# A change to a kernel

A Trainium2 kernel in raw Bass. Each change is traced through the code before it is run; then its result is given, and at the end why.

## The inputs

From the reference program:

~~~python
kernel_name = 'mk_xattn_ffn_d1_seqx_r4_6bf2ae'
~~~

The reference program's inputs, by name, type and shape:

~~~text
x: float32 [32, 256, 256]
fside_BxSxS_0: float32 [32, 256, 256]
ctx_1024: float32 [32, 256, 256]
mask_Bx16xSxS_bk1: bool [32, 16, 256, 256]
L0_xattn_Wq: float32 [1024, 256]
L0_xattn_bq: float32 [1024]
L0_xattn_Wk: float32 [1024, 256]
L0_xattn_bk: float32 [1024]
L0_xattn_Wgk: float32 [1024, 256]
L0_xattn_bgk: float32 [1024]
L0_xattn_Wv: float32 [1024, 256]
L0_xattn_bv: float32 [1024]
L0_xattn_Wgv: float32 [1024, 256]
L0_xattn_bgv: float32 [1024]
L0_xattn_Wo: float32 [256, 1024]
L0_xattn_bo: float32 [256]
L0_ffn_kernel: bfloat16 [256, 256]
L0_ffn_input_scale: float32 [1]
L0_ffn_kernel_scale: float32 [1]
L0_ffn_bias: bfloat16 [256]
~~~

## The kernel

This version passes the check below. Parts that the changes do not touch are left out, as marked.

~~~python
from contextlib import ExitStack
import concourse.bass as bass
from concourse import mybir
F32 = mybir.dt.float32
F32R = mybir.dt.float32r
BF16 = mybir.dt.bfloat16
FP8E5 = mybir.dt.float8e5
U8 = mybir.dt.uint8
U32 = mybir.dt.uint32
ALU = mybir.AluOpType
ACT = mybir.ActivationFunctionType
AX_X = mybir.AxisListType.X
P = 128
B, S, D, H = 32, 256, 256, 16
DK = 64
NK = 2 * S
QT = S // P
DT = D // P
KT = NK // P
GH = 4
NG = H // GH
GW = GH * DK
SCORE_SCALE = -1.0 / DK ** 0.5
LN_EPS = 1e-5
MASK_WEIGHT = 2.0 ** 116
E4_MAGIC = 1.5 * 2.0 ** 20
E4_MIN_NORMAL = 2.0 ** -6
# ... lines 28 to 37 stand in the diff
PREV = ("wo_prev", "xq_prev", "ff_prev")
FIRST_PLACE = (0, "A")
def chunks_of(first, last):
    def kept(place, chunk):
        kind, group = chunk
        if first and kind in PREV:
            return False
        return not (last and (kind == "zt_next" or place[0] >= 12))
    return {place: PLACES[place] for place in SLOT_ORDER if place in PLACES and kept(place, PLACES[place])}
# ... lines 47 to 52 stand in the diff
    per = sum(kind in kinds for kind, _ in STEADY)
    head = sum(kind in kinds for kind, _ in PROLOGUE)
    if isinstance(b, int) and b == 0:
        return head
    return per * b + (head + sum(kind in kinds for kind, _ in FIRST) - per)
ALL_KINDS = KV + ZQ + PREV
TAIL_AT = count_before(B - 1, ALL_KINDS) + len(chunks_of(False, True))
TOTAL_CHUNKS = TAIL_AT + len(PREV)
KV_TURN = {chunk: i % 2 for i, chunk in enumerate(chunk for chunk in STEADY if chunk[0] in KV)}
class Chunks:
    def __init__(self, b, first=False, last=False):
        self.b, self.at = b, chunks_of(first, last)
        self.order = list(self.at)
    def before(self, place, kinds=ALL_KINDS):
        n = sum(self.at[p][0] in kinds for p in self.order[:self.order.index(place)])
        return count_before(self.b, kinds) + n
    def through(self, kind, group, kinds=ALL_KINDS):
        for p in self.order:
            if self.at[p] == (kind, group):
                return self.before(p, kinds) + 1
        raise KeyError(kind)
def xattn_ffn_kernel(nc, x, side_t, ctx_t, mask, wq_t, bq, wk_t, bk, wgk_t, bgk, wv_t, bv, wgv_t, bgv,
                     wo_t, bo, ffn_w, s_in, s_k, ffn_bias, out):
    with ExitStack() as ctx:
        def sb(name, shape, dt):
            return ctx.enter_context(nc.sbuf_tensor(name, shape, dt))
        def psum(name, shape, dt=F32):
            return ctx.enter_context(nc.psum_tensor(name, shape, dt))
        def sem(name):
            return ctx.enter_context(nc.semaphore(name))
        names = ["q", "k", "gk", "v", "gv"]
        w_hi = {n: sb(f"w{n}_hi", [P, DT, H * DK], F32R) for n in names}
# ... lines 85 to 92 stand in the diff
        scales = sb("scales", [P, 8], F32)
        ident = sb("ident", [P, P], F32)
        ident_bf = sb("ident_bf", [P, P], BF16)
        mask_weight = sb("mask_weight", [P, P], BF16)
        side_raw = sb("side_raw", [P, DT, S], F32)
        kv_hi = sb("kv_hi", [P, DT, NK], F32R)
        kv_lo = sb("kv_lo", [P, DT, NK], F32R)
        x_sb = sb("x_sb", [P, QT, D], F32)
        xbo = sb("xbo", [P, QT, D], F32)
        zt_hi = sb("zt_hi", [P, DT, S], F32R)
        zt_lo = sb("zt_lo", [P, DT, S], F32R)
        o_t = sb("o_t", [P, H // 2, S], F32)
# ... lines 105 to 107 left out
        z2 = sb("z2", [P, QT * D], BF16)
        xq = sb("xq", [P, QT * D], BF16)
        xq_t = z2[:].rearrange("p (t s) -> p t s", t=DT)
        f1 = xq[:].rearrange("p (t d) -> p t d", t=QT)
        stats = sb("stats", [P, 2, QT, 6], F32)
        mv = sb("mv", [P, 2, QT, 2], F32)
# ... lines 114 to 125 stand in the diff
        pt_hi = sb("pt_hi", [P, 2, KT, S], F32R)
        pt_lo = sb("pt_lo", [P, 2, KT, S], F32R)
# ... lines 128 to 130 left out
        o_lo = sb("o_lo", [DK, S], F32)
        ps_scores = psum("ps_scores", [P, 2, QT, NK])
        ps_pt = psum("ps_pt", [P, 2, 2, S])
        ps_o = psum("ps_o", [P, 512])
        ps_misc = psum("ps_misc", [P, 512])
# ... lines 136 to 138 left out
        consts_loaded = sem("consts_loaded")
# ... lines 140 to 145 left out
        zeros_done = sem("zeros_done")
# ... lines 147 to 153 left out
        o_full = sem("o_full")
        misc_full = sem("misc_full")
# ... lines 156 to 161 stand in the diff
        pthi_done = sem("pthi_done")
        ptlo_done = sem("ptlo_done")
# ... lines 164 to 169 left out
        kv_split = sem("kv_split")
        xbo_done = sem("xbo_done")
# ... lines 172 to 182 left out
        quant_chain = sem("quant_chain")
        xq_done = sem("xq_done")
# ... lines 185 to 190 stand in the diff
        block = ctx.enter_context(nc.Block())
        waits_passed = {e: sem(f"waits_passed_{e}") for e in ("sp", "pool", "dve")}
        def wait_apart(engine, name, semaphore, value):
            engine.wait_ge(semaphore, value)
            engine.sem_inc(waits_passed[name], 1)
        @block.sync
        def _(sp):
            def load_mask(b, n):
                if not (isinstance(b, int) and b == 0 and n < 2):
                    wait_apart(sp, "sp", scores_done, H * b + GH * (n - 1))
                src = one(mask, b).rearrange("o p n -> (o p) n")
                sp.dma_start(mask_sb[:, n % 2, :],
                             src[:, n * GH * QT * S:(n + 1) * GH * QT * S]).then_inc(mask_loaded[n % 2], 16)
            def one(ap, b):
                return ap[b:b + 1] if isinstance(b, int) else ap[bass.ds(b, 1)]
            def load_x(b):
                sp.dma_start(x_sb[:], one(x, b).rearrange("o (t p) d -> p (o t) d", p=P)).then_inc(x_loaded, 16)
            def load_side(b):
                sp.dma_start(side_raw[:],
                             one(side_t, b).rearrange("o (t p) k -> p (o t) k", p=P)).then_inc(side_loaded, 16)
            def load_ctx(b):
                sp.dma_start(scr_b[:].rearrange("p (t k) -> p t k", t=DT),
                             one(ctx_t, b).rearrange("o (t p) k -> p (o t) k", p=P)).then_inc(ctx_loaded, 16)
            def load_weight(i):
                n = names[i]
                if i >= 2:
# ... lines 217 to 222 stand in the diff
            load_side(0)
            load_ctx(0)
            load_mask(0, 0)
            load_mask(0, 1)
# ... lines 227 to 253 stand in the diff
            batch(B - 1, last=True)
            store(B - 1)
            sp.wait_ge(out_stored, 16 * B)
        @block.gpsimd
        def _(pool):
            for dst, src in (
# ... lines 260 to 262 left out
                (bo_rows[:], bo.rearrange("(o n) -> o n", o=1).broadcast_to([P, D])),
                (fb_rows[:], ffn_bias.rearrange("(o n) -> o n", o=1).broadcast_to([P, D])),
# ... lines 265 to 274 stand in the diff
            nc.gpsimd.memset(ident[:], 0.0).then_inc(ident_zero, 1)
            pool.wait_ge(ident_zero, 1)
            nc.gpsimd.affine_select(out=ident[:], in_=ident[:], compare_op=ALU.not_equal, fill=1.0, base=0,
                                    pattern=[[-1, P]], channel_multiplier=1).then_inc(ident_done, 1)
            def rstd_of(which, mv_ready, var_ready, rstd_ready, n):
                wait_apart(pool, "pool", mv_ready, QT * n)
                nc.gpsimd.tensor_scalar(var_eps[:, which, :], mv[:, which, :, 1], 1.0, LN_EPS,
                                        ALU.mult, ALU.add).then_inc(var_ready, 1)
# ... lines 283 to 285 left out
            def split_rows(n, part):
                loaded = (side_loaded, ctx_loaded)[part]
                raw = (side_raw[:], scr_b[:].rearrange("p (t k) -> p t k", t=DT))[part]
                keys = slice(part * S, (part + 1) * S)
                wait_apart(pool, "pool", loaded, 16 * n)
                nc.gpsimd.tensor_scalar(kv_hi[:, :, keys], raw, 1.0, 0.0, ALU.mult, ALU.add).then_inc(kvhi_done, 1)
                pool.wait_ge(kvhi_done, 2 * (n - 1) + part + 1)
                nc.gpsimd.tensor_tensor(kv_lo[:, :, keys], raw, kv_hi[:, :, keys].bitcast(F32),
                                        ALU.subtract).then_inc(kv_split, 1)
            def copy_x(b):
                pool.wait_ge(z_done, QT * (b + 1))
# ... lines 297 to 313 stand in the diff
            def norm(g):
                wait_apart(pool, "pool", recip_done, g + 1)
                for t in range(QT):
                    nc.gpsimd.tensor_scalar(probs[:, slot_of(g), t, :], probs[:, slot_of(g), t, :],
                                            recips[:, slot_of(g), t:t + 1], 1.0,
                                            ALU.mult, ALU.mult).then_inc(norm_done, 1)
            def scale_quant_in(b):
                wait_apart(pool, "pool", z2_done, QT * (b + 1))
                nc.gpsimd.tensor_scalar(scr_a[:], z2[:], rs_in_col, 1.0, ALU.mult, ALU.mult).then_inc(v_done, 1)
            def finish(b, ff_freed):
                pool.wait_ge(misc_free, ff_freed)
                for t in range(QT):
                    nc.gpsimd.tensor_tensor(f1[:, t, :], f1[:, t, :], fb_rows[:], ALU.add).then_inc(f2_done, 1)
                pool.wait_ge(f2_done, QT * (b + 1))
                nc.gpsimd.tensor_tensor(y[:], y[:], f1[:], ALU.add).then_inc(out_done, 1)
            rstd_of(1, mv_x, var_x, rstd_x, 1)
            split_rows(1, 0)
# ... lines 331 to 337 stand in the diff
            def batch(b, first=False, last=False):
# ... lines 339 to 345 stand in the diff
                        slot[0] = (h + 1) % 2
                        norm(H * b + h + 1)
                    split_at((h, "A"))
# ... lines 349 to 358 left out
                    if h == 10 and not last:
                        pool.wait_ge(misc_full, Chunks(b, first, last).through("v1", 3))
# ... lines 361 to 365 left out
            with pool.Fori(1, B - 1) as b:
                batch(b)
            batch(B - 1, last=True)
            rstd_of(0, mv_y, var_y, rstd_y, B)
            scale_quant_in(B - 1)
            finish(B - 1, TOTAL_CHUNKS)
# ... lines 372 to 383 stand in the diff
                start = c.before(place)
                pe.wait_ge(misc_free, start)
                if kind == "q":
                    pe.wait_ge(zq_ready, c.before(place, ZQ))
                if kind == "k0" and n == 0:
                    pe.wait_ge(kv_split, 2 * (c.b + 2))
                run_chunk(kind, n, c.b).then_inc(misc_full, 1)
            def run_chunk(kind, n, b):
                if kind == "q":
                    for p in range(GH // 2):
                        cols = slice((n * GH // 2 + p) * P, (n * GH // 2 + p + 1) * P)
# ... lines 395 to 397 left out
                elif kind in ("k0", "k1"):
                    p = n * GH // 2 + int(kind[1])
                    cols = slice(p * P, (p + 1) * P)
                    for w, keys in (("k", slice(0, S)), ("gk", slice(S, NK))):
                        last = split_product(ps_misc[:, keys],
                                             lambda t: w_hi[w][:, t, cols], lambda t: w_lo[w][:, t, cols],
                                             lambda t: kv_hi[:, t, keys], lambda t: kv_lo[:, t, keys])
                elif kind in ("v0", "v1"):
                    half = int(kind[1])
                    w = ("v", "gv")[half]
                    cols = slice(n * GW, (n + 1) * GW)
# ... lines 409 to 417 stand in the diff
                elif kind == "wo_prev":
                    pe.wait_ge(wo_loaded, 16)
                    pe.wait_ge(o_done, H * b)
                    for t in range(QT):
                        for p in range(H // 2):
                            last = mm(ps_misc[:, t * D:(t + 1) * D], o_t[:, p, t * P:(t + 1) * P], wo_sb[:, p, :],
                                      start=(p == 0), stop=(p == H // 2 - 1))
                elif kind == "xq_prev":
                    pe.wait_ge(xq_done, b)
                    dst = ps_misc[:, 0:256].bitcast(BF16)
# ... lines 428 to 437 left out
            def transpose_z():
                for t in range(DT):
                    for q in range(QT):
                        last = nc.tensor.transpose(ps_misc[:, t * S + q * P:t * S + (q + 1) * P],
                                                   scr_a[:, q * D + t * P:q * D + (t + 1) * P], ident[:])
                return last
            def scores(h, g, free=True):
                n, i = h // GH, h % GH
                if free:
                    pe.wait_ge(exp_done, QT * (g - 1))
# ... lines 448 to 458 stand in the diff
            def transposes(h, g, first=False):
                pe.wait_ge(norm_done, QT * (g + 1))
# ... lines 461 to 469 left out
            def outputs(h, g, first=False):
# ... lines 471 to 473 left out
                n, i = h // GH, h % GH
                for kt in range(KT):
                    for pt in (pt_hi, pt_lo):
                        last = mm(ps_o[:, 0:S], v_hl[:, n % 2, kt, i, :], pt[:, h % 2, kt, :],
                                  start=(kt == 0 and pt is pt_hi), stop=(kt == KT - 1 and pt is pt_lo))
                last.then_inc(o_full, 1)
# ... lines 480 to 486 stand in the diff
                if kind == "q":
                    pe.wait_ge(zq_ready, 1)
                if kind == "k0":
                    pe.wait_ge(kv_split, 2)
# ... lines 491 to 496 stand in the diff
            def batch(b, first=False, last=False):
                c = Chunks(b, first, last)
                def do(place):
                    if place in c.at:
                        chunk(c, place)
                for h in range(H):
                    g = H * b + h
                    ahead = h + 2
                    if not (last and ahead >= H):
                        nxt = ahead // GH % NG
                        if ahead % GH == 0:
# ... lines 508 to 520 stand in the diff
                    if not (first and h == 0):
                        if (h - 1) % GH == 0:
                            n = (h - 1) // GH
                            if n > 0:
                                pe.wait_ge(kv_ready, c.through("v1", n, KV))
                        outputs((h - 1) % H, g - 1, first and h == 1)
                    do((h, "B"))
            batch(0, first=True)
            with pe.Fori(1, B - 1) as b:
                batch(b)
            batch(B - 1, last=True)
            outputs(H - 1, H * B - 1)
            for j, kind in enumerate(PREV):
                pe.wait_ge(misc_free, TAIL_AT + j)
# ... lines 535 to 547 stand in the diff
                        bias = qk_bias[:, 0, n * 2 + j:n * 2 + j + 1]
                    else:
                        p = n * 2 + int(kind[1])
                        bias = qk_bias[:, 1 + j, p:p + 1]
                    last = nc.scalar.activation(dst[:, j * S:(j + 1) * S], ps_misc[:, j * S:(j + 1) * S],
# ... lines 553 to 558 stand in the diff
                        act.wait_ge(kv_ready, kv_before - 1)
                    copy_out(kind, n).then_inc(misc_free, 1)
                elif kind in ZQ:
                    if not (early and zq_before < 1):
                        act.wait_ge(zq_ready, zq_before)
                    copy_out(kind, n).then_inc(misc_free, 1)
                elif kind == "xq_prev":
                    nc.scalar.copy(xq_t[:].rearrange("p t s -> p (t s)"),
                                   ps_misc[:, 0:256].bitcast(BF16)).then_inc(misc_free, 1)
                elif kind == "ff_prev":
                    nc.scalar.activation(f1[:].rearrange("p t d -> p (t d)"), ps_misc[:], ACT.Copy,
                                         scale=ss_col).then_inc(misc_free, 1)
            def exps(h, g, free=True):
# ... lines 572 to 574 left out
                for t in range(QT):
                    nc.scalar.activation(probs[:, h % 2, t, :], ps_scores[:, h % 2, t, :], ACT.Exp,
                                         bias=neg_max[:, h % 2, t:t + 1], scale=-1.0,
# ... lines 578 to 584 left out
            def o_los(g, first=False):
# ... lines 586 to 588 left out
                nc.scalar.copy(o_lo[:], ps_o[DK:P, 0:S]).then_inc(olo_done, 1)
# ... lines 590 to 619 left out
        def _(dve):
            V = nc.vector
            def e4m3fn(v, t, dst, n, halves=(0, 1)):
# ... lines 623 to 626 left out
                if 0 in halves:
                    step(1, V.tensor_scalar(t.bitcast(U32), v.bitcast(U32), 0x7F800000, None, ALU.bitwise_and))
                    step(2, V.tensor_scalar(t, t, E4_MIN_NORMAL, E4_MAGIC, ALU.max, ALU.mult))
                    step(3, V.tensor_tensor(v, v, t, ALU.add))
                if 1 not in halves:
                    return None
                step(4, V.tensor_tensor(v, v, t, ALU.subtract))
# ... lines 634 to 651 stand in the diff
                last.then_inc(zq_ready, 1)
            def moments(which, src, bn_ready, mv_ready, n):
                for t in range(QT):
                    V.bn_stats(stats[:, which, t, :], src[:, t, :]).then_inc(bn_ready, 1)
                for t in range(QT):
                    wait_apart(dve, "dve", bn_ready, QT * (n - 1) + t + 1)
                    V.bn_aggr(mv[:, which, t, :], stats[:, which, t, :]).then_inc(mv_ready, 1)
            def normalise(which, dst, src, done):
# ... lines 660 to 668 stand in the diff
                    if not (isinstance(b, int) and b == 1):
                        dve.wait_ge(out_stored, 16 * (b - 1))
                    V.tensor_tensor(y[:].rearrange("p t d -> p (t d)"), ps_misc[:],
                                    xbo[:].rearrange("p t d -> p (t d)"), ALU.add).then_inc(misc_free, 1)
                    dve.wait_ge(misc_free, before + 1)
                    moments(0, y, bn_y, mv_y, b)
            def mins(h, g):
                dve.wait_ge(scores_done, g + 1)
                V.tensor_reduce(neg_max[:, h % 2, :], ps_scores[:, h % 2, :, :], AX_X, ALU.min).then_inc(min_done, 1)
            def recip(h, g):
                dve.wait_ge(exp_done, QT * (g + 1))
                V.reciprocal(recips[:, h % 2, :], sums[:, h % 2, :]).then_inc(recip_done, 1)
            def pt_los(h, g):
                for k in range(2):
                    dve.wait_ge(pthi_done, 2 * g + k + 1)
                    V.tensor_tensor(pt_lo[:, h % 2, 2 * k:2 * k + 2, :], ps_pt[:, k, :, :],
                                    pt_hi[:, h % 2, 2 * k:2 * k + 2, :].bitcast(F32),
                                    ALU.subtract).then_inc(ptlo_done, 1)
            def o_adds(h, g):
                dve.wait_ge(olo_done, g + 1)
                e = h % 2
                V.tensor_tensor(o_t[e * DK:(e + 1) * DK, h // 2, :], ps_o[0:DK, 0:S], o_lo[:],
# ... lines 691 to 729 stand in the diff
            e4m3fn(v_w, t_w, ffn_q[:].rearrange("p t n -> p (t n)"), 1).then_inc(consts_done, 1)
            def split_weight(i):
# ... lines 732 to 734 left out
                hi = w_hi[n][:].rearrange("p t n -> p (t n)")
                dve.wait_ge(w_loaded[i % 2], 16 * (i // 2 + 1))
                V.tensor_scalar(hi, raw, scale, None, ALU.mult).then_inc(w_hi_done, 1)
                dve.wait_ge(w_hi_done, i + 1)
                V.scalar_tensor_tensor(out=w_lo[n][:].rearrange("p t n -> p (t n)"), in0=raw, scalar=scale,
                                       in1=hi.bitcast(F32), op0=ALU.mult, op1=ALU.subtract).then_inc(w_split, 1)
            split_chunk("zt_next", 0, 1, 0)
# ... lines 742 to 747 stand in the diff
            def quantise(b, half):
                if half == 0:
                    dve.wait_ge(v_done, b)
                last = e4m3fn(scr_a[:], scr_b[:], xq[:], b + 1, (half,))
                if half == 1:
                    last.then_inc(xq_done, 1)
            def normalise_y(b):
                dve.wait_ge(rstd_y, b)
                normalise(0, z2, y, z2_done)
            def batch(b, first=False, last=False):
# ... lines 758 to 764 stand in the diff
                        o_adds((h - 2) % H, g - 2)
                    if not (last and h == H - 1):
                        recip((h + 1) % H, g + 1)
                    if not (last and h >= H - 2):
                        mins((h + 2) % H, g + 2)
                    do((h, "A"))
                    pt_los(h, g)
                    do((h, "B"))
# ... lines 773 to 783 left out
            with dve.Fori(1, B - 1) as b:
                batch(b)
# ... lines 786 to 792 stand in the diff
def kernel(**inputs):
    import numpy as np
# ... lines 795 to 798 left out
    m = a["mask_Bx16xSxS_bk1"].reshape(B, H, QT, P, S).transpose(0, 3, 1, 2, 4).reshape(B, P, H * QT * S)
    def columns(name):
        return w[name].reshape(-1, P).T
    arrays = {
# ... lines 803 to 807 left out
        "wv_t": w["Wv"].T, "bv": w["bv"], "wgv_t": w["Wgv"].T, "bgv": w["bgv"], "wo_t": w["Wo"].T, "bo": w["bo"],
        "ffn_w": a["L0_ffn_kernel"], "s_in": a["L0_ffn_input_scale"], "s_k": a["L0_ffn_kernel_scale"],
        "ffn_bias": a["L0_ffn_bias"],
# ... lines 811 to 817 stand in the diff
    xattn_ffn_kernel(nc, *args)
    r = run_bass_kernel_spmd(nc, [arrays], core_ids=[0])
    return r.results[0]["out_dram"]
~~~

## The check

Each version is built for the chip and then run in the instruction-level simulator with its race detector on. The run must end, and the outputs must be finite and agree with the reference within bounds. A version can fail by a data race, a semaphore race, a deadlock, NaN or inf, wrong values, a read of memory that it has not written, or a refusal by the build. The simulator fills memory that was never written with NaN and refuses most reads of bytes that still belong to an earlier tile.

## Change 1, to the kernel above

~~~diff
--- before.py
+++ after.py
@@ -28,10 +28,10 @@
 E4_OVERFLOW = 1.69e33
 PLACES = {
     (1, "A"): ("wo_prev", 0), (6, "B"): ("xq_prev", 0), (7, "B"): ("ff_prev", 0), (11, "A"): ("zt_next", 0),
-    (0, "A"): ("q", 1), (0, "B"): ("k0", 1), (2, "A"): ("k1", 1), (2, "B"): ("v0", 1), (3, "A"): ("v1", 1),
-    (4, "A"): ("q", 2), (4, "B"): ("k0", 2), (5, "A"): ("k1", 2), (6, "A"): ("v0", 2), (7, "A"): ("v1", 2),
-    (8, "A"): ("q", 3), (8, "B"): ("k0", 3), (9, "A"): ("k1", 3), (9, "B"): ("v0", 3), (10, "A"): ("v1", 3),
-    (12, "A"): ("q", 0), (12, "B"): ("k0", 0), (13, "A"): ("k1", 0), (14, "A"): ("v0", 0), (15, "A"): ("v1", 0),
+    (0, "A"): ("k0", 1), (0, "B"): ("q", 1), (2, "A"): ("k1", 1), (2, "B"): ("v0", 1), (3, "A"): ("v1", 1),
+    (4, "A"): ("k0", 2), (4, "B"): ("q", 2), (5, "A"): ("k1", 2), (6, "A"): ("v0", 2), (7, "A"): ("v1", 2),
+    (8, "A"): ("k0", 3), (8, "B"): ("q", 3), (9, "A"): ("k1", 3), (9, "B"): ("v0", 3), (10, "A"): ("v1", 3),
+    (12, "A"): ("k0", 0), (12, "B"): ("q", 0), (13, "A"): ("k1", 0), (14, "A"): ("v0", 0), (15, "A"): ("v1", 0),
 }
 SLOT_ORDER = [(h, place) for h in range(H) for place in "AB"]
 PROLOGUE = [("zt_next", 0), ("q", 0), ("k0", 0), ("k1", 0), ("v0", 0), ("v1", 0)]
@@ -47,6 +47,8 @@
 FIRST = list(chunks_of(True, False).values())
 STEADY = list(chunks_of(False, False).values())
 KV = ("k0", "k1", "v0", "v1")
+K_KINDS = ("k0", "k1")
+V_KINDS = ("v0", "v1")
 ZQ = ("zt_next", "q")
 assert (H - 1, "B") not in PLACES
 def count_before(b, kinds):
@@ -85,8 +87,7 @@
         w_lo = {n: sb(f"w{n}_lo", [P, DT, H * DK], F32R) for n in names}
         wo_sb = sb("wo_sb", [P, H * DK // P, D], F32)
         ffn_q = sb("ffn_q", [P, DT, D], BF16)
-        vbias = sb("vbias", [P, 2, H * DK], BF16)
-        vbias_ones = sb("vbias_ones", [P, P], BF16)
+        v_bias = sb("v_bias", [P, 2, H * DK], F32)
         qk_bias = sb("qk_bias", [P, 3, H * DK // P], F32)
         bo_rows = sb("bo_rows", [P, D], F32)
         fb_rows = sb("fb_rows", [P, D], BF16)
@@ -114,12 +115,12 @@
         var_eps = sb("var_eps", [P, 2, QT], F32)
         rstd = sb("rstd", [P, 2, QT], F32)
         minus_half = sb("minus_half", [P, QT], F32)
-        q_hi = sb("q_hi", [P, 2, GH, S], F32R)
+        q_hh = sb("q_hh", [P, 2, GH, S], F32R)
         q_lo = sb("q_lo", [P, 2, GH, S], F32R)
-        k_hi = sb("k_hi", [P, 2, GH // 2, NK], F32R)
-        k_lo = sb("k_lo", [P, 2, GH // 2, NK], F32R)
+        k_hl = sb("k_hl", [P, 2, GH, NK], F32R)
         v_hl = sb("v_hl", [P, 2, KT, GH, 2 * DK], F32R)
         mask_sb = sb("mask_sb", [P, 2, GH * QT * S], U8)
+        k_split = sb("k_split", [P, 2, NK], F32R)
         kv_out = sb("kv_out", [P, 2, 512], F32)
         zq_out = sb("zq_out", [P, 512], F32)
         probs = sb("probs", [P, 2, QT, NK], F32)
@@ -156,6 +157,7 @@
         misc_free = sem("misc_free")
         kv_hi_part = sem("kv_hi_part")
         kv_ready = sem("kv_ready")
+        k_placed = sem("k_placed")
         zq_hi_part = sem("zq_hi_part")
         zq_ready = sem("zq_ready")
         exp_done = sem("exp_done")
@@ -185,6 +187,7 @@
         f2_done = sem("f2_done")
         out_done = sem("out_done")
         QUANT_STEPS = 5
+        K_PLACES = 16 * 4
         w_src = {"q": wq_t, "k": wk_t, "gk": wgk_t, "v": wv_t, "gv": wgv_t}
         stage = [probs[:].rearrange("p a b c -> p (a b c)"), o_t[:].rearrange("p a b -> p (a b)")]
         s_in_col, s_k_col, rs_in_col, rs_k_col, ss_col = (scales[:, i:i + 1] for i in range(5))
@@ -217,6 +220,13 @@
                     sp.wait_ge(w_split, i - 1)
                 sp.dma_start(stage[i % 2].rearrange("p (t n) -> p t n", t=DT),
                              w_src[n].rearrange("(t p) n -> p t n", p=P)).then_inc(w_loaded[i % 2], 16)
+            def place_keys(kind, n, kv_through):
+                wait_apart(sp, "sp", kv_ready, kv_through)
+                for e in range(2):
+                    k = k_hl[:, n % 2, 2 * int(kind[1]) + e, :]
+                    own, other = slice(e * DK, (e + 1) * DK), slice((1 - e) * DK, (2 - e) * DK)
+                    sp.dma_start(k[own].bitcast(F32), k_split[own, 0, :].bitcast(F32)).then_inc(k_placed, 16)
+                    sp.dma_start(k[other].bitcast(F32), k_split[own, 1, :].bitcast(F32)).then_inc(k_placed, 16)
             load_x(0)
             load_weight(0)
             load_weight(1)
@@ -227,27 +237,38 @@
             sp.dma_start(wo_sb[:], wo_t.rearrange("(t p) n -> p t n", p=P)).then_inc(wo_loaded, 16)
             for i in range(2, len(names)):
                 load_weight(i)
+            place_keys("k0", 0, 1)
+            place_keys("k1", 0, 2)
             def store(b):
                 wait_apart(sp, "sp", out_done, b + 1)
                 sp.dma_start(one(out, b).rearrange("o (t p) d -> p (o t) d", p=P), y[:]).then_inc(out_stored, 16)
             def batch(b, first=False, last=False):
-                if not first:
-                    load_mask(b, 1)
-                if not last:
-                    wait_apart(sp, "sp", kv_split, 2 * (b + 1))
-                    load_side(b + 1)
-                load_mask(b, 2)
-                if not last:
-                    wait_apart(sp, "sp", xbo_done, b + 1)
-                    load_x(b + 1)
-                    if not first:
-                        wait_apart(sp, "sp", xq_done, b)
-                    load_ctx(b + 1)
-                load_mask(b, 3)
-                if not first:
-                    store(b - 1)
-                if not last:
-                    load_mask(b + 1, 0)
+                c = Chunks(b, first, last)
+                for h in range(H):
+                    if h == 0:
+                        if not first:
+                            load_mask(b, 1)
+                        if not last:
+                            wait_apart(sp, "sp", kv_split, 2 * (b + 1))
+                            load_side(b + 1)
+                    if h == 2:
+                        load_mask(b, 2)
+                    if h == 3 and not last:
+                        wait_apart(sp, "sp", xbo_done, b + 1)
+                        load_x(b + 1)
+                    if h == 6:
+                        if not last:
+                            if not first:
+                                wait_apart(sp, "sp", xq_done, b)
+                            load_ctx(b + 1)
+                        load_mask(b, 3)
+                    if h == 9 and not first:
+                        store(b - 1)
+                    if h == 10 and not last:
+                        load_mask(b + 1, 0)
+                    kind, n = c.at.get((h, "A"), ("", 0))
+                    if kind in K_KINDS:
+                        place_keys(kind, n, c.before((h, "A"), KV) + 1)
             batch(0, first=True)
             with sp.Fori(1, B - 1) as b:
                 batch(b)
@@ -265,10 +286,8 @@
                 (s_in_col, s_in.rearrange("(o n) -> o n", o=1).broadcast_to([P, 1])),
                 (s_k_col, s_k.rearrange("(o n) -> o n", o=1).broadcast_to([P, 1])),
                 (xq[:].rearrange("p (t n) -> p t n", t=DT), ffn_w.rearrange("(t p) n -> p t n", p=P)),
-                (y[0:1, :, :].rearrange("p a b -> p (a b)"), bv[0:512].rearrange("(o n) -> o n", o=1)),
-                (xbo[0:1, :, :].rearrange("p a b -> p (a b)"), bv[512:1024].rearrange("(o n) -> o n", o=1)),
-                (y[32:33, :, :].rearrange("p a b -> p (a b)"), bgv[0:512].rearrange("(o n) -> o n", o=1)),
-                (xbo[32:33, :, :].rearrange("p a b -> p (a b)"), bgv[512:1024].rearrange("(o n) -> o n", o=1)),
+                (v_bias[:, 0, :], bv.rearrange("(o n) -> o n", o=1).broadcast_to([P, H * DK])),
+                (v_bias[:, 1, :], bgv.rearrange("(o n) -> o n", o=1).broadcast_to([P, H * DK])),
             ):
                 nc.gpsimd.dma_start(dst, src).then_inc(consts_loaded, 16)
             nc.gpsimd.memset(minus_half[:], -0.5)
@@ -297,17 +316,19 @@
                 for t in range(QT):
                     i = nc.gpsimd.tensor_tensor(xbo[:, t, :], x_sb[:, t, :], bo_rows[:], ALU.add)
                 i.then_inc(xbo_done, 1)
-            def split_chunk(kind, n, copied, before):
+            def split_chunk(kind, n, copied, before, k_before):
                 src = kv_out[:, KV_TURN[kind, n], :]
                 r = n % 2
-                if kind in ("k0", "k1"):
-                    hi, lo = k_hi[:, r, int(kind[1]), :], k_lo[:, r, int(kind[1]), :]
+                if kind in K_KINDS:
+                    hi, lo = k_split[:, 0, :], k_split[:, 1, :]
                 else:
                     half = int(kind[1])
                     v = v_hl[:, r, 2 * half:2 * half + 2, :, :].rearrange("p k h d -> p (k h) d")
                     src = src.rearrange("p (k d) -> p k d", d=DK)
                     hi, lo = v[:, :, 0:DK], v[:, :, DK:2 * DK]
                 wait_apart(pool, "pool", misc_free, copied)
+                if kind in K_KINDS and not (isinstance(k_before, int) and k_before == 0):
+                    wait_apart(pool, "pool", k_placed, K_PLACES * k_before)
                 nc.gpsimd.tensor_scalar(hi, src, 1.0, 0.0, ALU.mult, ALU.add).then_inc(kv_hi_part, 1)
                 pool.wait_ge(kv_hi_part, before + 1)
                 nc.gpsimd.tensor_tensor(lo, src, hi.bitcast(F32), ALU.subtract).then_inc(kv_ready, 1)
@@ -331,7 +352,7 @@
             split_rows(1, 1)
             pool.wait_ge(consts_done, 1)
             for j, (kind, n) in enumerate(PROLOGUE[2:]):
-                split_chunk(kind, n, j + 3, j)
+                split_chunk(kind, n, j + 3, j, j)
             slot = [0]
             def slot_of(g):
                 return slot[0]
@@ -339,7 +360,7 @@
                 c = Chunks(b, first, last)
                 def split_at(place):
                     if c.at.get(place, ("",))[0] in KV:
-                        split_chunk(*c.at[place], c.before(place) + 1, c.before(place, KV))
+                        split_chunk(*c.at[place], c.before(place) + 1, c.before(place, KV), c.before(place, K_KINDS))
                 for h in range(H):
                     split_at((h - 1, "B"))
                     if not (last and h == H - 1):
@@ -372,12 +393,12 @@
         @block.tensor
         def _(pe):
             mm = nc.tensor.matmul
-            def split_product(dst, a_hi, a_lo, b_hi, b_lo, more=False):
+            def split_product(dst, a_hi, a_lo, b_hi, b_lo):
                 n = 0
                 for t in range(DT):
                     for a, c in ((a_hi, b_hi), (a_lo, b_hi), (a_hi, b_lo)):
                         n += 1
-                        last = mm(dst, a(t), c(t), start=(n == 1), stop=(n == 3 * DT and not more))
+                        last = mm(dst, a(t), c(t), start=(n == 1), stop=(n == 3 * DT))
                 return last
             def chunk(c, place, first=False):
                 kind, n = c.at[place]
@@ -409,9 +430,8 @@
                     for i in range(2):
                         keys = slice((2 * half + i) * P, (2 * half + i + 1) * P)
                         dst = ps_misc[:, i * GW:(i + 1) * GW]
-                        split_product(dst, lambda t: kv_hi[:, t, keys], lambda t: kv_lo[:, t, keys],
-                                      lambda t: w_hi[w][:, t, cols], lambda t: w_lo[w][:, t, cols], more=True)
-                        last = mm(dst, vbias_ones[:], vbias[:, half, cols], start=False, stop=True)
+                        last = split_product(dst, lambda t: kv_hi[:, t, keys], lambda t: kv_lo[:, t, keys],
+                                             lambda t: w_hi[w][:, t, cols], lambda t: w_lo[w][:, t, cols])
                 elif kind == "zt_next":
                     pe.wait_ge(z_done, QT * (b + 2))
                     last = transpose_z()
@@ -448,11 +468,8 @@
                 for t in range(QT):
                     dst = ps_scores[:, h % 2, t, :]
                     rows = slice(t * P, (t + 1) * P)
-                    qh, ql = q_hi[:, n % 2, i, rows], q_lo[:, n % 2, i, rows]
-                    kh, kl = k_hi[:, n % 2, i // 2, :], k_lo[:, n % 2, i // 2, :]
-                    mm(dst, qh, kh, start=True, stop=False)
-                    mm(dst, qh, kl, start=False, stop=False)
-                    mm(dst, ql, kh, start=False, stop=False)
+                    mm(dst, q_hh[:, n % 2, i, rows], k_hl[:, n % 2, i, :], start=True, stop=False)
+                    mm(dst, q_lo[:, n % 2, i, rows], k_hl[:, n % 2, i, :], start=False, stop=False)
                     m = mask_sb[:, n % 2, (i * QT + t) * S:(i * QT + t + 1) * S].bitcast(FP8E5)
                     last = mm(dst[:, 0:S], mask_weight[:], m, start=False, stop=True)
                 last.then_inc(scores_done, 1)
@@ -480,7 +497,7 @@
             pe.wait_ge(consts_done, 1)
             pe.wait_ge(z_done, QT)
             transpose_z().then_inc(misc_full, 1)
-            pe.wait_ge(zeros_done, 2)
+            pe.wait_ge(zeros_done, 1)
             for j, (kind, n) in enumerate(PROLOGUE[1:]):
                 pe.wait_ge(misc_free, j + 1)
                 pe.wait_ge(w_split, {"q": 1, "k0": 3, "k1": 3, "v0": 4, "v1": 5}[kind])
@@ -491,6 +508,7 @@
                 run_chunk(kind, n, 0).then_inc(misc_full, 1)
             pe.wait_ge(zq_ready, 2)
             pe.wait_ge(kv_ready, 4)
+            pe.wait_ge(k_placed, K_PLACES * 2)
             pe.wait_ge(mask_loaded[0], 16)
             scores(0, 0, free=False)
             scores(1, 1, free=False)
@@ -508,13 +526,13 @@
                             bb = b + ahead // H
                             pe.wait_ge(mask_loaded[nxt % 2], 16 * (2 * bb + nxt // 2 + 1))
                             pe.wait_ge(zq_ready, c.through("q", nxt, ZQ))
-                            pe.wait_ge(kv_ready, c.through("k0", nxt, KV))
+                            pe.wait_ge(k_placed, K_PLACES * c.through("k0", nxt, K_KINDS))
                         if ahead % GH == 2:
                             if ahead == 2:
                                 if not first:
-                                    pe.wait_ge(kv_ready, c.before(FIRST_PLACE, KV))
+                                    pe.wait_ge(k_placed, K_PLACES * count_before(b, K_KINDS))
                             else:
-                                pe.wait_ge(kv_ready, c.through("k1", nxt, KV))
+                                pe.wait_ge(k_placed, K_PLACES * c.through("k1", nxt, K_KINDS))
                         scores(ahead % H, g + 2)
                     do((h, "A"))
                     transposes(h, g, first and h == 0)
@@ -535,13 +553,12 @@
                 run_chunk(kind, 0, B).then_inc(misc_full, 1)
         @block.scalar
         def _(act):
-            act.wait_ge(zeros_done, 2)
             def copy_out(kind, n):
                 if kind in KV:
                     dst = kv_out[:, KV_TURN.get((kind, n)), :]
                 else:
                     dst = zq_out[:]
-                if kind in ("v0", "v1", "zt_next"):
+                if kind == "zt_next":
                     return nc.scalar.copy(dst, ps_misc[:])
                 for j in range(2):
                     if kind == "q":
@@ -553,6 +570,8 @@
                                                 ACT.Identity, bias=bias)
                 return last
             def chunk(kind, n, before, kv_before, zq_before, b, early=False):
+                if kind in V_KINDS:
+                    return
                 act.wait_ge(misc_full, before + 1)
                 if kind in KV:
                     if not (early and kv_before < 2):
@@ -634,18 +653,24 @@
                 step(5, V.scalar_tensor_tensor(out=t, in0=v, scalar=E4_OVERFLOW, in1=v, op0=ALU.mult, op1=ALU.mult))
                 return V.scalar_tensor_tensor(out=dst, in0=t, scalar=0.0, in1=v, op0=ALU.mult, op1=ALU.add)
             def split_chunk(kind, n, copied, before):
+                twice = []
                 if kind == "q":
-                    heads = q_hi[:, n % 2].rearrange("p (a e) s -> p e a s", e=2), \
-                        q_lo[:, n % 2].rearrange("p (a e) s -> p e a s", e=2)
+                    hh = q_hh[:, n % 2].rearrange("p (a e) s -> p e a s", e=2)
+                    ql = q_lo[:, n % 2].rearrange("p (a e) s -> p e a s", e=2)
                     src = zq_out[:].rearrange("p (a s) -> p a s", s=S)
-                    parts = [(heads[0][e * DK:(e + 1) * DK, e], heads[1][e * DK:(e + 1) * DK, e],
-                              src[e * DK:(e + 1) * DK]) for e in range(2)]
+                    parts = []
+                    for e in range(2):
+                        own, other = slice(e * DK, (e + 1) * DK), slice((1 - e) * DK, (2 - e) * DK)
+                        parts.append((hh[own, e], ql[own, e], src[own]))
+                        twice.append((hh[other, e], src[own]))
                 else:
                     parts = [(zt_hi[:].rearrange("p t s -> p (t s)"), zt_lo[:].rearrange("p t s -> p (t s)"), zq_out[:])]
                 dve.wait_ge(misc_free, copied)
                 for hi, _, src in parts:
                     last = V.tensor_copy(hi, src)
                 last.then_inc(zq_hi_part, 1)
+                for hi, src in twice:
+                    V.tensor_copy(hi, src)
                 dve.wait_ge(zq_hi_part, before + 1)
                 for hi, lo, src in parts:
                     last = V.tensor_tensor(lo, src, hi.bitcast(F32), ALU.subtract)
@@ -660,9 +685,18 @@
                 for t in range(QT):
                     V.tensor_scalar(dst[:, t * D:(t + 1) * D], src[:, t, :], mv[:, which, t, 0:1],
                                     rstd[:, which, t:t + 1], ALU.subtract, ALU.mult).then_inc(done, 1)
-            def chunk(kind, n, before, zq_before, b):
+            def copy_values(kind, n, before, kv_before):
+                cols = slice(n * GW, (n + 1) * GW)
+                dve.wait_ge(misc_full, before + 1)
+                dve.wait_ge(kv_ready, kv_before - 1)
+                bias = v_bias[:, int(kind[1]):int(kind[1]) + 1, cols].broadcast_to([P, 2, GW])
+                V.tensor_tensor(kv_out[:, KV_TURN[kind, n], :].rearrange("p (k c) -> p k c", c=GW),
+                                ps_misc[:].rearrange("p (k c) -> p k c", c=GW), bias, ALU.add).then_inc(misc_free, 1)
+            def chunk(kind, n, before, zq_before, kv_before, b):
                 if kind in ZQ:
                     split_chunk(kind, n, before + 1, zq_before)
+                elif kind in V_KINDS:
+                    copy_values(kind, n, before, kv_before)
                 elif kind == "wo_prev":
                     dve.wait_ge(misc_full, before + 1)
                     dve.wait_ge(xbo_done, b)
@@ -691,39 +725,21 @@
                                 ALU.add).then_inc(o_done, 1)
             dve.wait_ge(x_loaded, 16)
             moments(1, x_sb, bn_x, mv_x, 1)
-            V.memzero(q_hi[:].rearrange("p a b c -> p (a b c)").bitcast(F32)).then_inc(zeros_done, 1)
             V.memzero(q_lo[:].rearrange("p a b c -> p (a b c)").bitcast(F32)).then_inc(zeros_done, 1)
             dve.wait_ge(rstd_x, 1)
             normalise(1, scr_a, x_sb, z_done)
             dve.wait_ge(ident_done, 1)
             V.tensor_copy(ident_bf[:], ident[:])
             V.tensor_scalar(mask_weight[:], ident[:], MASK_WEIGHT, None, ALU.mult).then_inc(prep_chain, 1)
-            dve.wait_ge(consts_loaded, 16 * 12)
+            dve.wait_ge(consts_loaded, 16 * 10)
             chain = [1]
             def link(ins):
                 chain[0] += 1
                 ins.then_inc(prep_chain, 1)
                 dve.wait_ge(prep_chain, chain[0])
-            link(V.memset(vbias[:], 0.0))
-            link(V.memset(vbias_ones[:], 0.0))
-            for row in (0, 32, 64):
-                link(V.memset(vbias_ones[row:row + 1, :], 1.0))
             link(V.tensor_scalar(qk_bias[:, 0, :], qk_bias[:, 0, :], SCORE_SCALE, None, ALU.mult))
             link(V.reciprocal(scales[:, 2:4], scales[:, 0:2]))
             link(V.tensor_tensor(ss_col, s_in_col, s_k_col, ALU.mult))
-            for half in range(2):
-                for i, src in enumerate((y, xbo)):
-                    row = src[half * 32:half * 32 + 1, :, :].rearrange("p a b -> p (a b)")
-                    cols = slice(i * 512, (i + 1) * 512)
-                    rest = ps_o[half * 32:half * 32 + 1, :]
-                    part = z2[half * 32:half * 32 + 1, :]
-                    link(V.tensor_copy(part, row))
-                    link(V.tensor_copy(vbias[0:1, half, cols], part))
-                    link(V.tensor_tensor(rest, row, part, ALU.subtract))
-                    link(V.tensor_copy(part, rest))
-                    link(V.tensor_copy(vbias[32:33, half, cols], part))
-                    link(V.tensor_tensor(rest, rest, part, ALU.subtract))
-                    link(V.tensor_copy(vbias[64:65, half, cols], rest))
             v_w = xbo[:].rearrange("p a b -> p (a b)")
             t_w = y[:].rearrange("p a b -> p (a b)")
             link(V.tensor_scalar(v_w, xq[:], rs_k_col, None, ALU.mult))
@@ -742,6 +758,8 @@
             for i in range(len(names)):
                 split_weight(i)
             split_chunk("q", 0, 2, 1)
+            copy_values("v0", 0, 4, 2)
+            copy_values("v1", 0, 5, 3)
             mins(0, 0)
             mins(1, 1)
             recip(0, 0)
@@ -758,7 +776,7 @@
                 c = Chunks(b, first, last)
                 def do(place):
                     if place in c.at:
-                        chunk(*c.at[place], c.before(place), c.before(place, ZQ), b)
+                        chunk(*c.at[place], c.before(place), c.before(place, ZQ), c.before(place, KV), b)
                 for h in range(H):
                     g = H * b + h
                     if not (first and h < 2):
@@ -786,7 +804,7 @@
             batch(B - 1, last=True)
             o_adds(H - 2, H * B - 2)
             o_adds(H - 1, H * B - 1)
-            chunk("wo_prev", 0, TAIL_AT, 0, B)
+            chunk("wo_prev", 0, TAIL_AT, 0, 0, B)
             normalise_y(B)
             quantise(B, 0)
             quantise(B, 1)
@@ -811,7 +829,7 @@
     }
     arrays = {f"{k}_dram": np.ascontiguousarray(v) for k, v in arrays.items()}
     nc = bacc.Bacc("TRN2", target_bir_lowering=False, num_devices=1,
-                   dynamic_dma_scratch_size=4096)
+                   dynamic_dma_scratch_size=1024)
     args = [nc.dram_tensor(k, v.shape, mybir.dt.from_np(v.dtype), kind="ExternalInput").ap()
             for k, v in arrays.items()]
     args.append(nc.dram_tensor("out_dram", (B, S, D), F32, kind="ExternalOutput").ap())
~~~

### Trace

1. The hunks, in order.
 - PLACES swaps "q" and "k0" inside h = 0, 4, 8, 12. K_KINDS and V_KINDS are new.
 - `vbias` and `vbias_ones` become fp32 `v_bias`. `q_hi` becomes `q_hh`. `k_hi`/`k_lo` become `k_hl [P,2,GH,NK]`. `k_split` and semaphore `k_placed` are new, with K_PLACES = 64.
 - SP gains `place_keys`, and its batch is spread over h. Pool loads 10 constants and splits K into `k_split`.
 - PE drops the bias matmul, scores with two products plus the mask, and waits on `k_placed`.
 - ACT skips V and drops the `zeros_done` wait. DVE writes `q_hh` in both halves, gains `copy_values`, and loses the vbias preparation and one memzero.
 - The DMA scratch goes from 4096 to 1024.

2. Space, bytes per partition. `k_hi`+`k_lo` = 16384 becomes `k_hl` = 16384, and `k_split` adds 4096. `v_bias` 8192 replaces 4096 + 256. Growth is 7936, and the scratch figure drops by 3072.
 Printed tensors: weights 81920; wo 8192; ffn_q 1024; v_bias 8192; biases, scales and identities 2688; side_raw 2048; kv 8192; x_sb, xbo, zt 8192; o_t 8192; z2, xq 2048; small 168; q 16384; k_hl 16384; v_hl 16384; mask 4096; k_split 4096; kv_out 4096; zq_out 2048; probs 8192; pt 16384; o_lo 1024. Sum 219944.
 Unprinted y, scr_a, scr_b and three small tiles would add about 6192 if sized as their uses suggest, giving 226136. Against 229376 − 1024 = 228352, about 2.2 KiB remains. The unseen lines keep this from being exact.

3. Is the new score algebra right? K chunk p holds head 2p on partitions 0–63 and head 2p+1 on 64–127. `place_keys` writes slot `2 * int(kind[1]) + e`: own half from `k_split[own, 0, :]` (hi), other half from `k_split[own, 1, :]` (lo).
 `q_hh` carries q_hi in both halves, so the first product is qh·kh + qh·kl. `q_lo` is zero outside its own half, so the second is ql·kh. These are the old three terms. `V.memzero(q_lo...)` supplies the zeros, only `ql[own, e]` is written later, and PE waits `zeros_done` 1, the one increment left.

4. Are the placing DMAs legal? Each side is [64, 512] fp32 with partitions in dim 0. Both sides are bitcast to F32, so there is no cast on a DMA from SP. The values were already rounded on writing F32R `k_split`. k0 fills slots 0 and 1, k1 slots 2 and 3, so every byte is written before use.

5. Can different DMAs meet a `k_placed` wait? Four DMAs × 16 = 64. Pool waits `K_PLACES * k_before` before overwriting `k_split`, and SP waits on the following `kv_ready` before issuing the next four. For k1 of the prologue the value is 64. Thus one chunk's DMAs have fully landed before the next chunk's are issued.
 `count_before(b, K_KINDS)` is 2, then 8b + 2; b = 1 gives 10 = 2 + 8. In the last batch, 8·31 + 2 + 6 = 256 chunks give 16384. The Trainium skill says a DMA's data has landed only at the full 16, and these waits use full totals.

6. Is `k_hl` overwritten while PE reads it? k0 of group 1 at (0,A) replaces group 3's heads 12 and 13, scored at h = 10, 11 before. k1,2 at (5,A) replaces heads 2 and 3, scored at h = 0, 1. k0,0 at (12,A) replaces heads 8 and 9, scored at h = 6, 7. Each chunk's `misc_full` follows those matmuls on PE, then ACT, Pool and SP follow it.
 `q_hh`: q2 at (4,B) follows heads 0–3 (scored by h = 1), and q0 at (12,B) follows head 11 at h = 9.

7. PE formerly waited at ahead == 2 on `kv_ready, c.before(FIRST_PLACE, KV)`, which also covered v0,0 and v1,0 of the previous batch. The new wait covers only K, and the later V wait is skipped when n == 0. Is head 0's `outputs` at h = 1 ordered after Pool's split of v1,0 at (15,A)?
 Before `outputs`, PE at h = 1 runs `transposes(h, g...)` with `pe.wait_ge(norm_done, QT * (g + 1))`, g = H*b + 1. Pool makes that norm in batch b at h = 0, after its split at h = 15 of batch b − 1. Pool is FIFO per Q7 core and an instruction completes only when all eight cores report, so the norm's increment follows the V writes. The order survives by that line.

8. `copy_values`: ps_misc is two 256-column blocks, key block then head·64 + d. The bias view [P,1,256] is broadcast over the key blocks, matching Pool's "(k h) d". The operands are one PSUM input and one SBUF input, legal on VectorE.
 `kv_before - 1` frees the kv_out turn: v0 in the prologue has kv_before 2, so it waits for k0's split. `copy_values("v0", 0, 4, 2)` matches misc index 4 after zt, q, k0, k1. PE's `misc_free` wait keeps one chunk in flight, so increments by ACT and DVE cannot be mistaken for each other.

9. `twice` copies carry no increment. They stand before the two subtractions, whose last one increments `zq_ready`, and VectorE is strict FIFO. One input at partitions 64–127 with output at 0–63 is a single-input copy, so no quadrant pair arises. Subtractions read only `parts`, whose copies `zq_hi_part` covers.

10. Constants: 12 − 4 + 2 = 10, matching `16 * 10`. `consts_done` follows on DVE, and PE waits it before any chunk, so ACT's removed `zeros_done` wait loses nothing in printed code. `prep_chain` still counts from 1.

11. Deadlock through SP? Prologue: k0 split, k0 placed, k1 split, k1 placed; PE then waits 128. Steady h = 0 needs scores of the previous batch; h = 2 needs heads 0–3, scored by PE h = 1; h = 6 needs `xq_done`, which PE needs at (6,B), and heads 4–7; h = 10 needs heads 8–11, scored at h = 9.
 PE needs k0,1 at h = 2, k1,1 at h = 4, k0,2 at h = 6, k0,3 at h = 10 and k1,3 at h = 12, each issued earlier on SP. The h = 3 wait needs Pool's `copy_x` before its k1,2 split, and the h = 9 store needs `finish` before Pool's (12,A). Those Pool lines are left out. Everything printed is consistent.

12. DVE at (2,B) waits for PE's v0, and PE needs only pt_los(2) and o_adds(0), already issued. At (14,A) it needs k0,0 split, which needs k1,3 placed at SP h = 9. No printed cycle closes.

13. Weighing: no certain fault. The residual risks are the unseen Pool placements and tight SBUF room. The riskiest access is head 0's read of `v_hl` without its old wait, closed by `pe.wait_ge(norm_done, QT * (g + 1))` at h = 1. A pass is forecast.

Verdict before the run: it passes the check (chance of passing: 83 in 100).

### Result

The version passed the check.

## Why change 1 passed

A near version failed with a data race:

~~~text
RaceCondition: Serialization hazard (Pool instruction with Q7 core 0 reading SBUF partitions 64-79 then Pool instruction with Q7 core 4 reading SBUF partitions 64-79): the earlier instruction is Pool instruction #32 and engine Pool is only synchronized with Pool instructions through #30 when the current instruction issues; two Q7 cores both reading, or both writing, the same 16 SBUF partitions at the same time can corrupt data and hang the Pool engine (seen on trn2 hardware). Make the Pool engine wait for the earlier instruction's completion before it issues the current one.
Earlier instruction:
[cut]
~~~

From that version to this one (the hunks that bear on the fault; 10 others are left out):

~~~diff
--- before.py
+++ after.py
@@ -120,4 +121,5 @@
         v_hl = sb("v_hl", [P, 2, KT, GH, 2 * DK], F32R)
         mask_sb = sb("mask_sb", [P, 2, GH * QT * S], U8)
+        k_split = sb("k_split", [P, 2, NK], F32R)
         kv_out = sb("kv_out", [P, 2, 512], F32)
         zq_out = sb("zq_out", [P, 512], F32)
@@ -217,4 +221,11 @@
                 sp.dma_start(stage[i % 2].rearrange("p (t n) -> p t n", t=DT),
                              w_src[n].rearrange("(t p) n -> p t n", p=P)).then_inc(w_loaded[i % 2], 16)
+            def place_keys(kind, n, kv_through):
+                wait_apart(sp, "sp", kv_ready, kv_through)
+                for e in range(2):
+                    k = k_hl[:, n % 2, 2 * int(kind[1]) + e, :]
+                    own, other = slice(e * DK, (e + 1) * DK), slice((1 - e) * DK, (2 - e) * DK)
+                    sp.dma_start(k[own].bitcast(F32), k_split[own, 0, :].bitcast(F32)).then_inc(k_placed, 16)
+                    sp.dma_start(k[other].bitcast(F32), k_split[own, 1, :].bitcast(F32)).then_inc(k_placed, 16)
             load_x(0)
             load_weight(0)
@@ -295,25 +317,20 @@
                     i = nc.gpsimd.tensor_tensor(xbo[:, t, :], x_sb[:, t, :], bo_rows[:], ALU.add)
                 i.then_inc(xbo_done, 1)
-            def split_chunk(kind, n, copied, before):
+            def split_chunk(kind, n, copied, before, k_before):
                 src = kv_out[:, KV_TURN[kind, n], :]
                 r = n % 2
-                if kind in ("k0", "k1"):
-                    parts = []
-                    for e in range(2):
-                        k = k_hl[:, r, 2 * int(kind[1]) + e, :]
-                        own, other = slice(e * DK, (e + 1) * DK), slice((1 - e) * DK, (2 - e) * DK)
-                        parts.append((k[own], k[other], src[own]))
+                if kind in K_KINDS:
+                    hi, lo = k_split[:, 0, :], k_split[:, 1, :]
                 else:
                     half = int(kind[1])
                     v = v_hl[:, r, 2 * half:2 * half + 2, :, :].rearrange("p k h d -> p (k h) d")
-                    parts = [(v[:, :, 0:DK], v[:, :, DK:2 * DK], src.rearrange("p (k d) -> p k d", d=DK))]
+                    src = src.rearrange("p (k d) -> p k d", d=DK)
+                    hi, lo = v[:, :, 0:DK], v[:, :, DK:2 * DK]
                 wait_apart(pool, "pool", misc_free, copied)
-                for hi, _, src in parts:
-                    last = nc.gpsimd.tensor_scalar(hi, src, 1.0, 0.0, ALU.mult, ALU.add)
-                last.then_inc(kv_hi_part, 1)
+                if kind in K_KINDS and not (isinstance(k_before, int) and k_before == 0):
+                    wait_apart(pool, "pool", k_placed, K_PLACES * k_before)
+                nc.gpsimd.tensor_scalar(hi, src, 1.0, 0.0, ALU.mult, ALU.add).then_inc(kv_hi_part, 1)
                 pool.wait_ge(kv_hi_part, before + 1)
-                for hi, lo, src in parts:
-                    last = nc.gpsimd.tensor_tensor(lo, src, hi.bitcast(F32), ALU.subtract)
-                last.then_inc(kv_ready, 1)
+                nc.gpsimd.tensor_tensor(lo, src, hi.bitcast(F32), ALU.subtract).then_inc(kv_ready, 1)
             def norm(g):
                 wait_apart(pool, "pool", recip_done, g + 1)
~~~

The easiest break was the partition move in K: head 2p+1 lies on partitions 64–127, and the lo part must reach the opposite half. Here Pool's split writes all partitions, `hi, lo = k_split[:, 0, :], k_split[:, 1, :]`, and SP does the cross-half moves with `sp.dma_start(k[other].bitcast(F32), k_split[own, 1, :].bitcast(F32))`.

The near version let Pool do it in halves: `parts.append((k[own], k[other], src[own]))`. For e = 1, `src[own]` starts at partition 64, so core 0 reads 64–79; an instruction over all partitions has core 4 there. The rule is the message's: two Q7 cores may not both read, or both write, one 16-partition group without a wait. The Trainium skill adds that consecutive Pool instructions are no barrier between cores.

The message says Pool is synchronized only through #30 when the later instruction issues. The pair is likely the e = 1 subtraction (#32) and the next full-width split, with #30 the second hi copy behind `pool.wait_ge(kv_hi_part, before + 1)`. `misc_free` does not cover the subtractions. With every operand of this split starting at partition 0, the split's core map no longer shifts. No chip run is shown.

The trace in hindsight. The forecast was right. Steps 5 and 7 decided it: full `k_placed` totals guard `k_split`, and the norm wait replaces the lost `kv_ready` wait. The recounts hold: 219944 bytes, growth 7936, 256 placed chunks giving 16384.

Step 12 is false in "PE needs only pt_los(2)": at h = 2 `outputs((h - 1) % H, ...)` takes head 1, so it reads head 1's `pt_lo`. The conclusion is unharmed.

No step asked at which partition Pool's operands start, the near version's fault. Steps 2, 11 and 12 leaned on left-out lines; the pass settles the room in SBUF and SP's order with `copy_x` and `finish` for the build and simulator.

To carry over. When a change makes Pool work on half the partitions, note each operand's start partition and look for a wait on Pool's own completion before the next instruction whose cores divide those partitions differently.
